# A change to a kernel

A Trainium2 kernel in raw Bass. Each change is traced through the code before it is run; then its result is given, and at the end why.

## The inputs

From the reference program:

~~~python
kernel_name = 'mk_vit_tower_cls_d1_tok_img768_r4_fcd72c'
~~~

The reference program's inputs, by name, type and shape:

~~~text
x: float32 [4, 3, 512, 192]
cls_tok: float32 [1, 1, 192]
L0_tok_freq_bands: float32 [6]
L0_tok_W: float32 [192, 6912]
L0_attn_w_qkv: float32 [192, 768]
L0_attn_temp: float32 [12, 1]
L0_attn_w_out: float32 [768, 192]
L0_attn_b_out: float32 [192]
L0_ffn_gate_w: float32 [8, 192]
L0_ffn_shared_gate: float32 [2, 768, 192]
L0_ffn_shared_up: float32 [2, 768, 192]
L0_ffn_shared_down: float32 [2, 192, 768]
L0_ffn_routed_gate: float32 [8, 768, 192]
L0_ffn_routed_up: float32 [8, 768, 192]
L0_ffn_routed_down: float32 [8, 192, 768]
~~~

## The kernel

This version passes the check below. Parts that the changes do not touch are left out, as marked.

~~~python
from contextlib import ExitStack, contextmanager
import numpy as np
import concourse.bass as bass
from concourse import mybir
F32 = mybir.dt.float32
F16 = mybir.dt.float16
I32 = mybir.dt.int32
U32 = mybir.dt.uint32
ALU = mybir.AluOpType
ACT = mybir.ActivationFunctionType
AX_X = mybir.AxisListType.X
B, SEQ, D = 4, 512, 192
P = 128
NX = B * SEQ
NT = NX // P + 1
CLS = NT - 1
T = NX + B
TPB = SEQ // P
KH = D // 2
BANDS = 6
VALS = 3 * D
XB = VALS // P
LEFT = VALS - XB * P
STEPS = XB * BANDS + BANDS // 2
HALF = NX // 2
HT_ = HALF // P
NH, DH = 12, 64
INNER = NH * DH
CH = INNER // P
HPC = P // DH
NE, NS = 8, 2
FF = 768
FC = FF // P
SLOT_TILES = (2 * T - NE) // P + NE
# ... lines 35 to 43 stand in the diff
COLS = 6
class Chain:
    def __init__(self, eng, sem):
        self.eng, self.sem, self.count, self.loops = eng, sem, 0, 0
    def __call__(self, ins):
        ins.then_inc(self.sem, 1)
# ... lines 50 to 52 left out
    def loop(self, trips, links):
        before = self.loops
        with self.eng.Fori(0, trips) as i:
            self.loops = before + i * links
            first = self.count
            yield i
            assert self.count == first + links, (self.count - first, links)
        self.loops = before
        self.count += links * (trips - 1)
def vit_tower(nc, x_t, freqs, w_tok, cls4, w_qkv, temp, w_out, b_out, gate_t, gu, sh_dn, ex_dn,
# ... lines 63 to 65 left out
    limit = nc.sbuf_base + nc.sbuf_bytes_remaining
    used = {}
    def at(name, shape, offset, dt=F32):
        size = -(-int(np.prod(shape[1:])) * (2 if dt == F16 else 4) // 32) * 32
        used[name] = nc.alloc_sbuf_tensor_at(name, shape, dt, offset=offset)
        assert offset + size <= limit, (name, offset + size, limit)
        return used[name], offset + size
    with ctx:
        o = base
        h_res, o = at("h_res", [P, NT, D], o)
        x16, _ = at("x16", [KH, 2, 2, T], o, F16)
        xn_t, o = at("xn_t", [KH, 2, T], o)
        ident, o = at("ident", [P, P], o)
        ones, o = at("ones", [P, P], o)
        tri, o = at("tri", [P, P], o)
# ... lines 81 to 84 left out
        gate_sb, o = at("gate_sb", [KH, 2, NE], o)
        iota_sb, o = at("iota_sb", [P, SLOT_TILES + NE], o)
        valid_sb, o = at("valid_sb", [P, NT], o)
        before, _ = at("before", [1, SLOT_TILES, NE], o)
        place, _ = at("place", [P, NT, NE], o)
        logit, o = at("logit", [P, NT, NE], o)
        mask, _ = at("mask", [P, NT, NE], o)
        score, o = at("score", [P, NT, NE], o)
        top, o = at("top", [P, NT, 8], o)
        total, _ = at("total", [P, NT, NE], o)
# ... lines 95 to 101 left out
        weight, o = at("weight", [P, 2, NT], o)
# ... lines 103 to 110 left out
        peak, o = at("peak", [P, 2], o)
        root, o = at("root", [P, 1], o)
# ... lines 113 to 143 stand in the diff
        scratch, o = at("scratch", [P, SEQ], o)
        w_out_b, o = at("w_out_b", [P, CH, D], o)
# ... lines 146 to 150 left out
        soft, o = at("soft", [NH, 4], o)
        dots, o = at("dots", [P, CH], o)
# ... lines 153 to 160 stand in the diff
        xn, _ = at("xn", [P, NT, D], xn_at)
        zeros, _ = at("zeros", [P, 4, D], xn_at)
        sh_dn_sb, sh16, sh_raw = [], [], []
        for i in range(NS):
            t_, o = at(f"sh_dn{i}", [P, FC, D], rest_at)
            sh_dn_sb.append(t_)
            sh_raw.append(at(f"sh_raw{i}", [KH, 2, 2 * FF], o + PIECE * 4)[0])
# ... lines 168 to 177 stand in the diff
        sx_t[0], o = at("sx_t0", [KH, 2, 2, P], o, F16)
# ... lines 179 to 191 stand in the diff
        def sem(name):
            return ctx.enter_context(nc.semaphore(name))
        s_const = sem("constants_loaded")
        s_x = [sem(f"x_{name}_loaded") for name in ("first_block", "half0", "half1")]
        s_wtok = [sem(f"w_tok_{name}_loaded") for name in ("first", "rest")]
# ... lines 197 to 204 left out
        s_used = sem("features_used")
# ... lines 206 to 212 left out
        s_xnt = sem("normalised_columns_ready")
        s_hb = sem("bias_added")
        s_q = sem("projection_ready")
        s_qe = sem("projection_evacuated")
        s_nl = sem("norm_weights_ready")
        s_lg = sem("logits_ready")
        s_mx = sem("logit_maximum_ready")
# ... lines 220 to 224 left out
        s_y = sem("attention_out_ready")
        s_ye = sem("attention_out_added")
        s_stage = [sem(f"weights_staged{i}") for i in range(2)]
        s_norm = sem("weight_norms_taken")
        s_peak = sem("weight_peak_ready")
        s_peakt = sem("weight_peak_moved")
# ... lines 231 to 237 stand in the diff
        s_mask = sem("mask_ready")
        s_cnt = sem("counts_ready")
# ... lines 240 to 242 left out
        s_shw = [sem(f"shared{i}_weights_loaded") for i in range(2)]
        s_exw = sem("expert_gate_up_loaded")
        s_exd = sem("expert_down_loaded")
        s_gu = sem("shared_gate_up_ready")
        s_silu = sem("shared_silu_ready")
        s_h = sem("shared_hidden_ready")
        s_dn = sem("shared_hidden_used")
        s_ya = sem("shared_out_added")
# ... lines 251 to 262 left out
        s_gat = [sem(f"rows_gathered{b}") for b in range(B + 1)]
        s_out = sem("out_stored")
        block = ctx.enter_context(nc.Block())
        def tile_rows(t):
            return P if t < CLS else B
        def columns(t):
            return slice(t * P, t * P + tile_rows(t))
        def tiles_of(group, last):
            own = [group * TPB + t for t in range(TPB)]
            return own + [CLS] if group == (B - 1 if last else 0) else own
# ... lines 273 to 279 stand in the diff
            return nc.vector.tensor_scalar(high, raw, w_up[0:KH], None, ALU.mult)
        def low_part(low, high, raw):
            return nc.vector.scalar_tensor_tensor(out=low, in0=raw, scalar=w_up[0:KH], in1=high, op0=ALU.mult, op1=ALU.subtract)
        @block.sync
        def _(sp):
# ... lines 285 to 309 left out
            for n in range(SLOT_TILES // 4):
                sp.dma_start(zero_rows[n], zeros[:]).then_inc(s_zeroed, 16)
            gu_flat = gu.rearrange("e k a n -> (e k a n)").rearrange("(p n) -> p n", p=P)
            for n in range(2):
                sp.dma_start(stage[:, n], gu_flat[:, n * NORM:(n + 1) * NORM]).then_inc(s_stage[n], 16)
            with sp.Fori(1, NORM_PIECES // 2) as i:
# ... lines 316 to 328 stand in the diff
            sp.wait_ge(s_ya, B + 2)
            sp.dma_start(sh_raw[1][:], gu[1]).then_inc(s_shw[1], 16)
            sp.dma_start(sh_dn_sb[1][:], sh_dn[1]).then_inc(s_shw[1], 16)
            with sp.Fori(0, SLOT_TILES // 2 - 1) as i:
                for n in range(2):
                    sp.wait_ge(s_xt, 2 * i + n + 1)
# ... lines 335 to 342 left out
        def _(pool):
            nc.gpsimd.memset(zeros[:], 0.0).then_inc(s_zero, 1)
            pool.wait_ge(s_attnw, 16 * 6)
            for g in range(B):
                pool.wait_ge(s_xn, g + 1)
# ... lines 348 to 353 stand in the diff
                    pool.wait_ge(s_xnt, NT + at_ + 1)
                    nc.gpsimd.tensor_tensor(x16[:, 1, :, columns(t)], cols_sb[:, at_ % COLS, :, 0:r], x16[:, 0, :, columns(t)],
                                            ALU.subtract).then_inc(s_xl, 1)
            pool.wait_ge(s_slot, 2)
            pool.wait_ge(s_zeroed, 16 * (SLOT_TILES // 4))
            for t in range(NT):
                r = tile_rows(t)
                for j in range(2):
# ... lines 362 to 377 stand in the diff
            for t in range(NT):
                r = tile_rows(t)
                for j in range(2):
                    nc.gpsimd.indirect_dma_start(
                        gat[0:r, j, t, :], None, slots_y,
                        bass.IndirectOffsetOnAxis(ap=slot[0:r, j, t:t + 1], axis=0)).then_inc(s_gat[t // TPB], 16)
        @block.scalar
        def _(act):
# ... lines 386 to 400 left out
            def deviations(n, group):
                act.wait_ge(s_var, n * B + group + 1)
                first, own = group * TPB, tiles_of(group, n == 1)
                ins = nc.scalar.activation(std[:, first:first + TPB], mean_var[:, first:first + TPB, 1], ACT.Sqrt, bias=eps_sb[:])
                if CLS in own:
                    ins = nc.scalar.activation(std[0:B, CLS:CLS + 1], mean_var[0:B, CLS, 1:2], ACT.Sqrt, bias=eps_sb[0:B])
                ins.then_inc(s_std, 1)
            def norm_columns(n, group):
                for j, t in enumerate(tiles_of(group, n == 1)):
                    r = tile_rows(t)
                    act.wait_ge(s_xnp, n * NT + order(n, group) + j + 1)
                    moved = ps[0:KH, bank(n, group, j), 0:2 * r].rearrange("p (k n) -> p k n", k=2)
                    if n == 0:
                        nc.scalar.copy(xn_t[:, :, columns(t)], moved).then_inc(s_xnt, 1)
                        continue
                    at_ = order(n, group) + j
                    if at_ >= COLS:
                        act.wait_ge(s_xl, at_ - COLS + 1)
                        act.wait_ge(s_rl, at_ - COLS + 1)
                    nc.scalar.mul(cols_sb[:, at_ % COLS, :, 0:r], moved, X_UP)
                    nc.scalar.mul(x16[:, 0, :, columns(t)], moved, X_UP).then_inc(s_xnt, 1)
# ... lines 422 to 455 left out
            norm_columns(0, 2)
            norm_columns(0, 3)
# ... lines 458 to 480 stand in the diff
                                     scale=gu_down[:]).then_inc(s_rs, 1)
            def hidden_columns(j, n):
                act.wait_ge(s_ht, j + 1)
                nc.scalar.copy(hid_t[n][:], ps[:, 6:8, :].rearrange("p a n -> p (a n)")[:, 0:FF].rearrange("p (c n) -> p c n", c=FC)).then_inc(s_hte, 1)
# ... lines 485 to 491 left out
            with act.Fori(1, SLOT_TILES // 2) as i:
                for n in range(2):
                    hidden_columns(2 * i + n - 1, 1 - n)
                    silu(2 * i + n, n)
                    store(2 * i + n - 1, 1 - n)
# ... lines 497 to 503 stand in the diff
            nc.vector.memset(half_pi[:], float(np.pi / 2))
            nc.vector.memset(eps_sb[:], EPS)
            nc.vector.memset(ones[:], 1.0).then_inc(s_used, RING)
            nc.vector.memset(std[:], 1.0).then_inc(s_feat, 2 * RING)
            nc.vector.memset(rstd[:], 1.0).then_inc(s_ye, 1)
# ... lines 509 to 534 left out
            def normalise(n, group):
                own = tiles_of(group, n == 1)
                dve.wait_ge(s_std, n * B + group + 1)
                first = group * TPB
                if CLS in own:
                    nc.vector.reciprocal(rstd[0:B, CLS:CLS + 1], std[0:B, CLS:CLS + 1])
                link(nc.vector.reciprocal(rstd[:, first:first + TPB], std[:, first:first + TPB]))
                for t in own:
                    r = tile_rows(t)
                    last = nc.vector.tensor_scalar(xn[0:r, t], h_res[0:r, t, :], mean_var[0:r, t, 0:1], rstd[0:r, t:t + 1],
                                                   ALU.subtract, ALU.mult)
                last.then_inc(s_xn, 1)
# ... lines 547 to 583 left out
            def norms(b):
                dve.wait_ge(s_qe, b * (CH + 1) + CH + 1)
                link(nc.vector.tensor_tensor(norm_sq[:], norm_sq[:], w_sq[:, bass.ds(b % 2, 1), :, SEQ].rearrange("p a c -> p (a c)"), ALU.add))
                link(nc.vector.tensor_scalar(norm_sq[:], norm_sq[:], 1e-24, None, ALU.max))
# ... lines 588 to 595 stand in the diff
                nc.vector.tensor_reduce(soft[:, 0:1], lg[:], AX_X, ALU.max, negate=True).then_inc(s_mx, 1)
                dve.wait_ge(s_exp, b + 1)
# ... lines 598 to 619 left out
            def attended(b):
                dve.wait_ge(s_y, b + 1)
                for t in range(TPB):
                    last = nc.vector.tensor_tensor(h_res[:, bass.ds(b * TPB + t, 1), :], y_tile(t).rearrange("p (a d) -> p a d", a=1),
                                                   h_res[:, bass.ds(b * TPB + t, 1), :], ALU.add)
                last.then_inc(s_ye, 1)
                dve.wait_ge(s_ye, b + 2)
                for t in range(TPB):
                    last = nc.vector.bn_stats(stats[:, bass.ds(b * TPB + t, 1)].rearrange("p a s -> p (a s)"),
                                              h_res[:, bass.ds(b * TPB + t, 1), :].rearrange("p a d -> p (a d)"))
                link(last)
            dve.wait_ge(s_hb, NT)
            norms(0)
            with link.loop(B - 1, 19 + 1) as b:
# ... lines 634 to 660 stand in the diff
            nc.vector.tensor_tensor(logit[:], lg_ps, over_experts(row[:, 0]), ALU.subtract).then_inc(s_rm, 1)
# ... lines 662 to 674 left out
            def picks():
# ... lines 676 to 683 left out
                for j in range(2):
                    last = nc.vector.tensor_tensor(weight[:, j], top[:, :, j], row[:, 0], ALU.mult)
                link(last)
# ... lines 687 to 693 stand in the diff
                link(last)
                link(nc.vector.tensor_tensor(place[:], total[:], place[:], ALU.subtract))
                link(nc.vector.tensor_tensor(place[:], place[:], in_tile, ALU.add))
                link(nc.vector.tensor_scalar(tiles_i[:], total[:, CLS], 1.0 / P, 0.5 - 0.5 / P, ALU.mult, ALU.add))
                link(nc.vector.tensor_copy(tiles_f[:, 0], tiles_i[:]))
                link(nc.vector.tensor_tensor_scan(tiles_f[:, 1], ones[:, 0:NE], tiles_f[:, 0], 0.0, ALU.mult, ALU.add))
                link(nc.vector.tensor_tensor(tiles_f[:, 2], tiles_f[:, 1], tiles_f[:, 0], ALU.subtract))
                link(nc.vector.tensor_scalar(tiles_f[:, 2], tiles_f[:, 2], float(P), None, ALU.mult))
            def slots():
# ... lines 703 to 708 left out
                link(nc.vector.tensor_tensor(before[:], tiles_f[0:1, 1:2].to_broadcast([1, SLOT_TILES, NE]),
# ... lines 710 to 761 stand in the diff
                moved = ps[0:KH, 3 * n, 0:2 * P].rearrange("p (k n) -> p k n", k=2)
                nc.vector.tensor_scalar(sx_t[n][:, 0], moved, X_UP, None, ALU.mult).then_inc(s_xte, 1)
                dve.wait_ge(s_xte, 2 * j + 1)
                nc.vector.scalar_tensor_tensor(out=sx_t[n][:, 1], in0=moved, scalar=X_UP, in1=sx_t[n][:, 0],
                                               op0=ALU.mult, op1=ALU.subtract).then_inc(s_xte, 1)
# ... lines 767 to 788 left out
            for n in range(2):
# ... lines 790 to 809 stand in the diff
            def tokens(step, r, w, first, last):
                for which in range(2):
                    pe.wait_ge(s_feat, 2 * RING + 2 * step + which + 1)
                    for j in range(HT_):
                        ins = mm(ps[:, j, 0:D], feat[r][:, which, j * P:(j + 1) * P], w(which),
# ... lines 815 to 817 left out
            for half in range(2):
# ... lines 819 to 826 left out
                with pe.Fori(1, XB) as c:
                    for k in range(BANDS):
                        tokens(half * STEPS + c * BANDS + k, k % RING,
                               lambda a: flat[:, bass.ds((c * BANDS + k) * 2 * D + a * D, D)], False, False)
# ... lines 831 to 842 stand in the diff
            def project(b, chunks):
                for c in chunks:
                    if c >= 2:
                        pe.wait_ge(s_qe, b * (CH + 1) + c - 1)
                    for k in range(2):
                        ins = mm(ps[:, c % 2, :], w_qkv_sb[:, k, c * P:(c + 1) * P], xn_t[:, k, bass.ds(b * SEQ, SEQ)],
# ... lines 849 to 856 left out
            def logits(b):
                pe.wait_ge(s_nl, b + 1)
                half_ = bass.ds(b % 2, 1)
                for c in range(CH):
                    mm(ps[0:NH, 3, :], norm_lhs[:, c], w_sq[:, half_, c, 0:SEQ], start=c == 0, stop=c == CH - 1)
# ... lines 862 to 870 stand in the diff
                    mm(ps[:, 6 + c % 2, :], spread_sb[:, c], pi[:, 0:SEQ], start=True, stop=True).then_inc(s_pb, 1)
            def attention_out(b):
                pe.wait_ge(s_wo, 2 * b + 2)
                pe.wait_ge(s_ye, b + 1)
                for c in range(CH):
                    for t in range(TPB):
                        ins = mm(y_tile(t), wp[:, c, t * P:(t + 1) * P], w_out_b[:, c], start=c == 0 and t % 2 == 0, stop=c == CH - 1,
                                 skip_group_check=True)
                ins.then_inc(s_y, 1)
# ... lines 880 to 895 left out
            with pe.Fori(0, B - 1) as b:
                logits(b)
                pe.wait_ge(s_qe, (b + 1) * (CH + 1))
                project(b + 1, range(CH // 2))
                spread_pi(b)
                project(b + 1, range(CH // 2, CH))
# ... lines 902 to 975 stand in the diff
            def slot_transposes(n, loads):
                pe.wait_ge(s_sxe[n], 16 * loads)
                for k in range(2):
                    ins = nc.tensor.transpose(ps[0:KH, 3 * n, k * P:(k + 1) * P], sx[:, n, k * KH:(k + 1) * KH], ident[:])
                ins.then_inc(s_xt, 1)
            def gate_up(n, e, parts):
# ... lines 982 to 989 stand in the diff
                pe.wait_ge(s_rh, j + 1)
                pe.wait_ge(s_rye, j + 1)
                for c in range(FC):
                    ins = nc.tensor.transpose(ps[:, 6 + c // 4, (c % 4) * P:(c % 4 + 1) * P], hid[:, n, c * P:(c + 1) * P], ident[:])
                ins.then_inc(s_ht, 1)
# ... lines 995 to 1016 left out
            last = SLOT_TILES - 1
            e = [expert_of(last - 1), expert_of(last)]
            routed(last, 1, e[1], e[0], None)
            hidden_transposes(last, 1)
# ... lines 1021 to 1030 stand in the diff
    full = w[:XB * P].reshape(XB, P, BANDS, 2, D).transpose(1, 0, 2, 3, 4).reshape(P, XB * BANDS, 2, D)
    left = w[XB * P:].reshape(LEFT, BANDS // 2, 2, 2, D).transpose(2, 0, 1, 3, 4).reshape(P, BANDS // 2, 2, D)
# ... lines 1033 to 1072 left out
~~~

## The check

Each version is built for the chip and then run in the instruction-level simulator with its race detector on. The run must end, and the outputs must be finite and agree with the reference within bounds. A version can fail by a data race, a semaphore race, a deadlock, NaN or inf, wrong values, a read of memory that it has not written, or a refusal by the build. The simulator fills memory that was never written with NaN and refuses most reads of bytes that still belong to an earlier tile.

## Change 1, to the kernel above

~~~diff
--- before.py
+++ after.py
@@ -35,9 +35,11 @@
 SLOTS = SLOT_TILES * P
 EPS = 1e-5
 RING = 3
+GU = 2 * 2 * FF
 PIECE = 512
-GU_PIECES = 2 * 2 * FF // PIECE
-GU = 2 * 2 * FF
+GU_PIECES = GU // PIECE
+ROW = 2 * FF
+PER_BLOCK = (2 * NE - 1) // (B - 1)
 X_UP = 4096.0
 NORM_PIECES = 2 * (XB - 1) * BANDS
 NORM = (NS + NE) * KH * GU // P // NORM_PIECES
@@ -113,31 +115,20 @@
         w_up, o = at("w_up", [P, 1], o)
         gu_down, o = at("gu_down", [P, 1], o)
         experts_at = o
-        down_at = experts_at + (NE * GU + PIECE) * 4
+        pad_at = experts_at + NE * GU * 4
+        down_at = pad_at + ROW * 4
         rest_at = down_at + NE * FC * D * 4
         o = experts_at
         x_sb, o = at("x_sb", [P, XB + 1, NX], o)
-        w_tok_sb, o = at("w_tok_sb", [P, STEPS, 2, D], o)
         feat = []
         for r in range(RING):
             t_, o = at(f"feat{r}", [P, 2, HALF], o)
             feat.append(t_)
         turns, o = at("turns", [P, HALF], o, I32)
         phase = []
-        for r in range(RING):
-            t_, o = at(f"phase{r}", [P, 2, HALF], o)
-            phase.append(t_)
-        freq_sb, o = at("freq_sb", [P, BANDS + BANDS // 2], o)
-        w_qkv_sb, o = at("w_qkv_sb", [KH, 2, INNER], o)
-        w_out_sb, o = at("w_out_sb", [P, CH, D], o)
-        heads_sb, o = at("heads_sb", [P, CH, NH], o)
-        spread_sb, o = at("spread_sb", [NH, CH, P], o)
-        temp_sb, o = at("temp_sb", [NH, 1], o)
-        bias_sb, o = at("bias_sb", [P, D], o)
-        stage, o = at("stage", [P, 2, NORM], o)
-        weight_norms, o = at("weight_norms", [P, NORM_PIECES], o)
-        assert o <= limit - NT * D * 4
-        o = experts_at
+        t_, phases_end = at("phase0", [P, 2, HALF], o)
+        phase.append(t_)
+        cols_sb, o = at("cols", [KH, COLS, 2, P], experts_at)
         w_sb, o = at("w_sb", [P, 2, CH, SEQ + 1], o)
         w_sq, o = at("w_sq", [P, 2, CH, SEQ + 1], o)
         wp, o = at("wp", [P, CH, SEQ + 1], o)
@@ -153,8 +144,24 @@
         cls_dots, o = at("cls_dots", [P, CH], o)
         neg_attn, o = at("neg_attn", [P, CH], o)
         wp_cls, o = at("wp_cls", [P, CH, B], o)
-        ex16 = nc.alloc_sbuf_tensor_at("ex16", [KH, NE * GU_PIECES * 2 * PIECE], F16, offset=experts_at)
-        ex_raw = nc.alloc_sbuf_tensor_at("ex_raw", [KH, NE, 2, 2 * FF], F32, offset=experts_at + PIECE * 4)
+        o = max(o, phases_end)
+        w_qkv_sb, o = at("w_qkv_sb", [KH, 2, INNER], o)
+        w_out_sb, o = at("w_out_sb", [P, CH, D], o)
+        heads_sb, o = at("heads_sb", [P, CH, NH], o)
+        spread_sb, o = at("spread_sb", [NH, CH, P], o)
+        temp_sb, o = at("temp_sb", [NH, 1], o)
+        bias_sb, o = at("bias_sb", [P, D], o)
+        assert o <= down_at
+        for r in range(1, RING):
+            t_, o = at(f"phase{r}", [P, 2, HALF], o)
+            phase.append(t_)
+        w_tok_sb, o = at("w_tok_sb", [P, STEPS, 2, D], o)
+        freq_sb, o = at("freq_sb", [P, BANDS + BANDS // 2], o)
+        stage, o = at("stage", [P, 2, NORM], o)
+        weight_norms, o = at("weight_norms", [P, NORM_PIECES], o)
+        assert o <= limit - NT * D * 4
+        ex16 = nc.alloc_sbuf_tensor_at("ex16", [KH, NE * GU * 2], F16, offset=experts_at)
+        ex_raw = nc.alloc_sbuf_tensor_at("ex_raw", [KH, NE, 2, 2 * FF], F32, offset=experts_at + ROW * 4)
         ex_dn_sb, o = at("ex_dn_sb", [P, NE, FC, D], down_at)
         assert o == rest_at
         xn_at = (limit - NT * D * 4) // 32 * 32
@@ -168,10 +175,8 @@
             t_, o = at(f"sh16_{i}", [KH, GU_PIECES, 2, PIECE], o, F16)
             sh16.append(t_)
         shared_end = o
-        cols_sb, _ = at("cols", [KH, COLS, 2, P], shared_end + PIECE * 4)
-        sh_silu, o = at("sh_silu", [P, 2, SEQ], o)
         sh_h, o = at("sh_h", [P, 2, SEQ], o)
-        assert o <= xn_at
+        assert max(o, shared_end + PIECE * 4) <= xn_at
         o = xn_at
         sx, o = at("sx", [P, 2, D], o)
         sx_t = [None, None]
@@ -179,13 +184,12 @@
         sx_t[1], o = at("sx_t1", [KH, 2, 2, P], o, F16)
         hid, o = at("hid", [P, 2, FF], o)
         sy, o = at("sy", [P, 2, D], o)
-        o = shared_end + PIECE * 4
+        o = pad_at
         hid_t = [None, None]
         hid_t[0], o = at("hid_t0", [P, FC, P], o)
         hid_t[1], o = at("hid_t1", [P, FC, P], o)
-        assert o <= xn_at
+        assert o <= down_at
         o = experts_at
-        sh_silu1, o = at("sh_silu1", [P, 2, SEQ], o)
         sh_h1, o = at("sh_h1", [P, 2, SEQ], o)
         gat, o = at("gat", [P, 2, NT, D], o)
         ps = ctx.enter_context(nc.psum_tensor("ps", [P, 8, 512], F32))
@@ -231,7 +235,8 @@
         s_root = sem("weight_root_ready")
         s_xl = sem("low_columns_ready")
         s_split = [sem(f"shared{i}_weights_split") for i in range(NS)]
-        s_exsplit = sem("expert_weights_split")
+        s_exhigh = sem("expert_high_parts_ready")
+        s_exlow = sem("expert_low_parts_ready")
         s_rl = sem("router_logits_ready")
         s_rm = sem("router_maximum_taken")
         s_re = sem("router_exp_ready")
@@ -273,7 +278,11 @@
         def order(n, group):
             return group * TPB + (group > 0 and n == 0)
         def bank(n, group, j):
-            return 4 + (order(n, group) + j) % 4
+            return 4 + (order(0, group) + j) % 4 if n == 0 else (order(1, group) + j) % 2
+        TRANSPOSED = (4, 2)
+        CLASS_UNIT = B * FC
+        def unit(s, b, c):
+            return s * (CLASS_UNIT + 1) + b * FC + c
         def y_tile(t, r=P):
             return ps[0:r, 4 + t // 2, (t % 2) * D:(t % 2 + 1) * D]
         def high_part(high, raw):
@@ -316,13 +325,15 @@
                 for n in range(2):
                     sp.wait_ge(s_norm, 2 * i + n - 1)
                     sp.dma_start(stage[:, n], gu_flat[:, bass.ds((2 * i + n) * NORM, NORM)]).then_inc(s_stage[n], 16)
-            sp.wait_ge(s_ye, B + 2)
+            sp.wait_ge(s_used, 2 * STEPS + RING)
+            sp.wait_ge(s_peak, 1)
             sp.dma_start(sh_raw[0][:], gu[0]).then_inc(s_shw[0], 16)
             sp.dma_start(sh_dn_sb[0][:], sh_dn[0]).then_inc(s_shw[0], 16)
             for e in range(NE):
+                sp.dma_start(ex_dn_sb[:, e], ex_dn[e]).then_inc(s_exd, 16)
+            sp.wait_ge(s_ye, B + 2)
+            for e in range(NE):
                 sp.dma_start(ex_raw[:, e], gu[NS + e]).then_inc(s_exw, 16)
-            for e in range(NE):
-                sp.dma_start(ex_dn_sb[:, e], ex_dn[e]).then_inc(s_exd, 16)
             sp.wait_ge(s_scat, 16 * 2 * NT)
             for n in range(2):
                 sp.dma_start(sx[:, n], slots_x[n * P:(n + 1) * P, :]).then_inc(s_sxe[n], 16)
@@ -348,6 +359,19 @@
                 for t in tiles_of(g, False):
                     r = tile_rows(t)
                     nc.gpsimd.tensor_tensor(h_res[0:r, t], h_res[0:r, t], bias_sb[0:r, :], ALU.add).then_inc(s_hb, 1)
+            def split_shared(i):
+                pool.wait_ge(s_shw[i], 32)
+                flat_raw = sh_raw[i][:].rearrange("p k n -> p (k n)")
+                for p in range(GU_PIECES):
+                    raw, (high, low) = flat_raw[:, p * PIECE:(p + 1) * PIECE], (sh16[i][:, p, 0], sh16[i][:, p, 1])
+                    nc.gpsimd.tensor_scalar(raw, raw, w_up[0:KH], None, ALU.mult).then_inc(s_split[i], 1)
+                    pool.wait_ge(s_split[i], 3 * p + 1)
+                    nc.gpsimd.tensor_copy(high, raw).then_inc(s_split[i], 1)
+                    pool.wait_ge(s_split[i], 3 * p + 2)
+                    nc.gpsimd.tensor_tensor(low, raw, high, ALU.subtract).then_inc(s_split[i], 1)
+                    pool.wait_ge(s_split[i], 3 * p + 3)
+            pool.wait_ge(s_nl, 1)
+            split_shared(0)
             for g in range(B):
                 for j, t in enumerate(tiles_of(g, True)):
                     at_, r = order(1, g) + j, tile_rows(t)
@@ -362,16 +386,7 @@
                     nc.gpsimd.indirect_dma_start(
                         slots_x, bass.IndirectOffsetOnAxis(ap=slot[0:r, j, t:t + 1], axis=0),
                         xn[0:r, t, :], None).then_inc(s_scat, 16)
-            pool.wait_ge(s_shw[1], 32)
-            flat_raw = sh_raw[1][:].rearrange("p k n -> p (k n)")
-            for p in range(GU_PIECES):
-                raw, (high, low) = flat_raw[:, p * PIECE:(p + 1) * PIECE], (sh16[1][:, p, 0], sh16[1][:, p, 1])
-                nc.gpsimd.tensor_scalar(raw, raw, w_up[0:KH], None, ALU.mult).then_inc(s_split[1], 1)
-                pool.wait_ge(s_split[1], 3 * p + 1)
-                nc.gpsimd.tensor_copy(high, raw).then_inc(s_split[1], 1)
-                pool.wait_ge(s_split[1], 3 * p + 2)
-                nc.gpsimd.tensor_tensor(low, raw, high, ALU.subtract).then_inc(s_split[1], 1)
-                pool.wait_ge(s_split[1], 3 * p + 3)
+            split_shared(1)
             for n in range(2):
                 pool.wait_ge(s_rst[n], 16 * (SLOT_TILES // 2))
             pool.wait_ge(s_ry, SLOT_TILES)
@@ -458,23 +473,38 @@
             with act.Fori(0, B - 1) as b:
                 exponentials(b)
                 attention_columns(b + 1)
+            for g in range(B - 1):
+                deviations(1, g)
             exponentials(B - 1)
-            for g in range(B):
-                deviations(1, g)
-                if g >= 1:
-                    norm_columns(1, g - 1)
+            for g in range(B - 1):
+                norm_columns(1, g)
+            deviations(1, B - 1)
             norm_columns(1, B - 1)
             act.wait_ge(s_rm, 1)
             nc.scalar.activation(score[:], logit[:], ACT.Exp, scale=1.0 / X_UP).then_inc(s_re, 1)
-            def shared(s, silu):
-                def block_(first, n):
-                    for c in range(FC):
-                        act.wait_ge(s_gu, first + c + 1)
-                        nc.scalar.activation(silu[:, c % 2, 0:n], ps[:, 2 * (c % 2), 0:n], ACT.Silu, scale=gu_down[:]).then_inc(s_silu, 1)
-                with act.Fori(0, B) as b:
-                    block_((s * (B + 1) + b) * FC, SEQ)
-                block_((s * (B + 1) + B) * FC, B)
-            shared(0, sh_silu)
+            def silu_chunk(u, c, hidden):
+                act.wait_ge(s_gu, u + 1)
+                act.wait_ge(s_dn, u + 1)
+                nc.scalar.activation(hidden[:, c % 2], ps[:, 2 * (c % 2), :], ACT.Silu, scale=gu_down[:]).then_inc(s_silu, 1)
+            def silu_class(u, hidden):
+                act.wait_ge(s_gu, u + 1)
+                act.wait_ge(s_dn, u + 1)
+                nc.scalar.activation(hidden[:, 0, 0:FC * B], ps[:, 0, 0:FC * B], ACT.Silu, scale=gu_down[:]).then_inc(s_silu, 1)
+            raw_flat = ex_raw[:].rearrange("p e k n -> p (e k n)")
+            def high_part(p):
+                act.wait_ge(s_exlow, p)
+                nc.scalar.activation(ex16[:, bass.ds(p * (2 * ROW), ROW)], raw_flat[:, bass.ds(p * ROW, ROW)], ACT.Copy,
+                                     scale=w_up[0:KH]).then_inc(s_exhigh, 1)
+            for c in range(FC):
+                silu_chunk(unit(0, 0, c), c, sh_h)
+            act.wait_ge(s_exw, 16 * NE)
+            with act.Fori(1, B) as b:
+                for c in range(FC):
+                    silu_chunk(unit(0, b, c), c, sh_h)
+                    if c < PER_BLOCK:
+                        high_part((b - 1) * PER_BLOCK + c)
+            high_part(2 * NE - 1)
+            silu_class(CLASS_UNIT, sh_h)
             def silu(j, n):
                 act.wait_ge(s_rg, j + 1)
                 nc.scalar.activation(hid[:, n, :], ps[:, 3 * n:3 * n + 3, :].rearrange("p a n -> p (a n)")[:, 0:FF], ACT.Silu,
@@ -497,7 +527,10 @@
             hidden_columns(SLOT_TILES - 1, 1)
             store(SLOT_TILES - 1, 1)
             act.wait_ge(s_ry, SLOT_TILES)
-            shared(1, sh_silu1)
+            with act.Fori(0, B) as b:
+                for c in range(FC):
+                    silu_chunk(unit(1, b, c), c, sh_h1)
+            silu_class(unit(1, B, 0), sh_h1)
         @block.vector
         def _(dve):
             link = Chain(dve, s_dchain)
@@ -588,8 +621,9 @@
                 link(nc.vector.reciprocal(inv_sq[:], norm_sq[:]))
                 nc.vector.tensor_tensor(norm_lhs[:], heads_sb[:], inv_sq[:].rearrange("p (c a) -> p c a", a=1).to_broadcast([P, CH, NH]),
                                         ALU.mult).then_inc(s_nl, 1)
-            def attend(b):
+            def attend(b, meanwhile=lambda: None):
                 w = w_sb[:, bass.ds(b % 2, 1)].rearrange("p a c n -> p (a c) n")
+                meanwhile()
                 dve.wait_ge(s_lg, b + 1)
                 nc.vector.tensor_scalar(lg[:, 0:SEQ], ps[0:NH, 3, :], temp_sb[:], None, ALU.mult)
                 link(nc.vector.tensor_scalar(lg[:, SEQ:SEQ + 1], ps[0:NH, 2, 32:33], temp_sb[:], None, ALU.mult))
@@ -634,27 +668,20 @@
                 attend(b)
                 norms(b + 1)
                 attended(b)
-            attend(B - 1)
-            attended(B - 1)
             for g in range(B - 1):
                 deviation_inputs(1, g)
+            def second_norms():
+                for g in range(B - 1):
+                    normalise(1, g)
+            attend(B - 1, second_norms)
+            attended(B - 1)
             dve.wait_ge(s_y, B + 1)
-            nc.vector.tensor_tensor(h_res[0:B, CLS, :], ps[0:B, 0, 0:D], h_res[0:B, CLS, :], ALU.add).then_inc(s_ye, 1)
+            nc.vector.tensor_tensor(h_res[0:B, CLS, :], ps[0:B, 6, 0:D], h_res[0:B, CLS, :], ALU.add).then_inc(s_ye, 1)
             dve.wait_ge(s_ye, B + 2)
             deviation_inputs(1, B - 1)
-            for g in range(B):
-                normalise(1, g)
-            dve.wait_ge(s_shw[0], 32)
-            flat_raw = sh_raw[0][:].rearrange("p k n -> p (k n)")
-            for p in range(GU_PIECES):
-                raw, (high, low) = flat_raw[:, p * PIECE:(p + 1) * PIECE], (sh16[0][:, p, 0], sh16[0][:, p, 1])
-                link(high_part(high, raw))
-                last = low_part(low, high, raw)
-                if p < GU_PIECES - 1:
-                    link(last)
-            last.then_inc(s_split[0], 1)
+            normalise(1, B - 1)
             dve.wait_ge(s_rl, NT)
-            lg_ps = ps[:, 3, 0:NT * NE].rearrange("p (t e) -> p t e", e=NE)
+            lg_ps = ps[:, 2, 0:NT * NE].rearrange("p (t e) -> p t e", e=NE)
             def over_experts(x):
                 return x.rearrange("p (t a) -> p t a", a=1).to_broadcast([P, NT, NE])
             link(nc.vector.tensor_reduce(row[:, 0], lg_ps, AX_X, ALU.max))
@@ -687,7 +714,7 @@
             def places():
                 dve.wait_ge(s_cnt, 1)
                 in_tile = ps[:, 6, 0:NT * NE].rearrange("p (t e) -> p t e", e=NE)
-                of_tile = ps[:, 7, 0:NT * NE].rearrange("p (t e) -> p t e", e=NE)
+                of_tile = ps[:, 6, NT * NE:2 * NT * NE].rearrange("p (t e) -> p t e", e=NE)
                 link(nc.vector.tensor_copy(place[:], of_tile))
                 for e in range(NE):
                     last = nc.vector.tensor_tensor_scan(total[:, :, e], ones[:, 0:NT], place[:, :, e], 0.0, ALU.mult, ALU.add)
@@ -710,52 +737,51 @@
                                              iota_sb[0:1, 0:SLOT_TILES].rearrange("p (t a) -> p t a", a=1).to_broadcast([1, SLOT_TILES, NE]), ALU.is_le))
                 link(nc.vector.tensor_reduce(expert_f[:], before[:], AX_X, ALU.add))
                 nc.vector.tensor_scalar(expert_i[:], expert_f[:], float(NE - 1), None, ALU.min).then_inc(s_te, 1)
-            def hidden_chunk(nth, c, n, silu, hidden):
-                dve.wait_ge(s_silu, nth * FC + c + 1)
-                dve.wait_ge(s_dn, nth * FC + c + 1)
-                nc.vector.scalar_tensor_tensor(out=hidden[:, c % 2, 0:n], in0=ps[:, 2 * (c % 2) + 1, 0:n], scalar=gu_down[:],
-                                               in1=silu[:, c % 2, 0:n], op0=ALU.mult, op1=ALU.mult).then_inc(s_h, 1)
-            def shared_out(nth, b, own):
-                dve.wait_ge(s_dn, nth * FC + FC + 2)
-                for t in range(own):
-                    if own == 1:
-                        h, y = h_res[0:B, CLS, :], y_tile(0, B)
-                    else:
-                        h, y = h_res[:, bass.ds(b * TPB + t, 1), :], y_tile(t).rearrange("p (a d) -> p a d", a=1)
-                    last = nc.vector.scalar_tensor_tensor(out=h, in0=y, scalar=1.0 / NS, in1=h, op0=ALU.mult, op1=ALU.add)
+            def low_part(p):
+                dve.wait_ge(s_exhigh, p + 1)
+                nc.vector.scalar_tensor_tensor(out=ex16[:, bass.ds(p * (2 * ROW) + ROW, ROW)], in0=raw_flat[:, bass.ds(p * ROW, ROW)],
+                                               scalar=w_up[0:KH], in1=ex16[:, bass.ds(p * (2 * ROW), ROW)],
+                                               op0=ALU.mult, op1=ALU.subtract).then_inc(s_exlow, 1)
+            def hidden_chunk(u, c, hidden):
+                dve.wait_ge(s_silu, u + 1)
+                nc.vector.scalar_tensor_tensor(out=hidden[:, c % 2], in0=ps[:, 2 * (c % 2) + 1, :], scalar=gu_down[:],
+                                               in1=hidden[:, c % 2], op0=ALU.mult, op1=ALU.mult).then_inc(s_h, 1)
+            def hidden_class(u, hidden):
+                dve.wait_ge(s_silu, u + 1)
+                nc.vector.scalar_tensor_tensor(out=hidden[:, 0, 0:FC * B], in0=ps[:, 1, 0:FC * B], scalar=gu_down[:],
+                                               in1=hidden[:, 0, 0:FC * B], op0=ALU.mult, op1=ALU.mult).then_inc(s_h, 1)
+            def shared_out(s, b):
+                dve.wait_ge(s_dn, unit(s, b, FC) + 2)
+                for t in range(TPB):
+                    h = h_res[:, bass.ds(b * TPB + t, 1), :]
+                    last = nc.vector.scalar_tensor_tensor(out=h, in0=y_tile(t).rearrange("p (a d) -> p a d", a=1), scalar=1.0 / NS, in1=h,
+                                                          op0=ALU.mult, op1=ALU.add)
                 last.then_inc(s_ya, 1)
+            def shared_out_class(s):
+                dve.wait_ge(s_dn, unit(s, B, 0) + 3)
+                nc.vector.scalar_tensor_tensor(out=h_res[0:B, CLS, :], in0=ps[0:B, 2, 0:D], scalar=1.0 / NS, in1=h_res[0:B, CLS, :],
+                                               op0=ALU.mult, op1=ALU.add).then_inc(s_ya, 1)
+            raw_flat = ex_raw[:].rearrange("p e k n -> p (e k n)")
             for c in range(FC):
-                hidden_chunk(0, c, SEQ, sh_silu, sh_h)
+                hidden_chunk(c, c, sh_h)
                 if c == 0:
                     best_scores()
                 if c == 1:
                     best_experts()
                 if c == 2:
                     picks()
-                if c == 4:
-                    places()
-            shared_out(0, 0, TPB)
+            shared_out(0, 0)
+            places()
             slots()
-            raw_flat = ex_raw[:].rearrange("p e k n -> p (e k n)")
-            per_block = NE * GU_PIECES // (B - 1)
-            dve.wait_ge(s_exw, 16 * NE)
-            with link.loop(B - 1, 2 * per_block - 1) as i:
+            with dve.Fori(1, B) as b:
                 for c in range(FC):
-                    hidden_chunk(i + 1, c, SEQ, sh_silu, sh_h)
-                    for p in range(c * per_block // FC, (c + 1) * per_block // FC):
-                        at_ = i * (per_block * PIECE) + p * PIECE
-                        raw = raw_flat[:, bass.ds(at_, PIECE)]
-                        high, low = ex16[:, bass.ds(at_ * 2, PIECE)], ex16[:, bass.ds(at_ * 2 + PIECE, PIECE)]
-                        link(high_part(high, raw))
-                        last = low_part(low, high, raw)
-                        if p < per_block - 1:
-                            link(last)
-                last.then_inc(s_exsplit, 1)
-                dve.wait_ge(s_exsplit, i + 1)
-                shared_out(i + 1, i + 1, TPB)
-            for c in range(FC):
-                hidden_chunk(B, c, B, sh_silu, sh_h)
-            shared_out(B, 0, 1)
+                    hidden_chunk(unit(0, b, c), c, sh_h)
+                    if c < PER_BLOCK:
+                        low_part((b - 1) * PER_BLOCK + c)
+                shared_out(0, b)
+            low_part(2 * NE - 1)
+            hidden_class(CLASS_UNIT, sh_h)
+            shared_out_class(0)
             dve.wait_ge(s_scat, 16 * 2 * NT)
             def slot_columns(j, n):
                 dve.wait_ge(s_xt, j + 1)
@@ -790,20 +816,26 @@
                 dve.wait_ge(s_rst[n], 16 * (SLOT_TILES // 2 - 1))
                 routed_out(SLOT_TILES - 2 + n, n)
             dve.wait_ge(s_ry, SLOT_TILES)
-            for b in range(B + 1):
-                own = [b * TPB + t for t in range(TPB)] if b < B else [CLS]
-                n = SEQ if b < B else B
+            def combine(b, own, j):
+                if j == 0:
+                    dve.wait_ge(s_gat[b], 16 * 2 * len(own))
+                for t in own:
+                    r = tile_rows(t)
+                    last = nc.vector.scalar_tensor_tensor(out=h_res[0:r, t], in0=gat[0:r, j, t], scalar=weight[0:r, j, t:t + 1],
+                                                          in1=h_res[0:r, t], op0=ALU.mult, op1=ALU.add)
+                link(last)
+            for b in range(B):
+                own = [b * TPB + t for t in range(TPB)]
                 for c in range(FC):
-                    hidden_chunk(B + 1 + b, c, n, sh_silu1, sh_h1)
-                    if c == 2:
-                        dve.wait_ge(s_gat[b], 16 * 2 * len(own))
+                    hidden_chunk(unit(1, b, c), c, sh_h1)
                     if c in (2, 4):
-                        for t in own:
-                            r, j = tile_rows(t), c // 2 - 1
-                            last = nc.vector.scalar_tensor_tensor(out=h_res[0:r, t], in0=gat[0:r, j, t], scalar=weight[0:r, j, t:t + 1],
-                                                                  in1=h_res[0:r, t], op0=ALU.mult, op1=ALU.add)
-                        link(last)
-                shared_out(B + 1 + b, b, len(own))
+                        combine(b, own, c // 2 - 1)
+                if b == B - 1:
+                    combine(B, [CLS], 0)
+                    combine(B, [CLS], 1)
+                shared_out(1, b)
+            hidden_class(unit(1, B, 0), sh_h1)
+            shared_out_class(1)
         @block.tensor
         def _(pe):
             mm = nc.tensor.matmul
@@ -831,12 +863,12 @@
                 for k in range(BANDS // 2):
                     s = XB * BANDS + k
                     tokens(half * STEPS + s, k % RING, lambda a: w_tok_sb[:, s, a], False, k == BANDS // 2 - 1)
-            def transposed_tokens(n, group):
+            def transposed_tokens(n, group, part=slice(None)):
                 pe.wait_ge(s_xn, n * B + group + 1)
-                for j, t in enumerate(tiles_of(group, n == 1)):
+                for j, t in list(enumerate(tiles_of(group, n == 1)))[part]:
                     r, at_ = tile_rows(t), order(n, group) + j
-                    if at_ >= 4:
-                        pe.wait_ge(s_xnt, n * NT + at_ - 3)
+                    if at_ >= TRANSPOSED[n]:
+                        pe.wait_ge(s_xnt, n * NT + at_ - TRANSPOSED[n] + 1)
                     for k in range(2):
                         ins = nc.tensor.transpose(ps[0:KH, bank(n, group, j), k * r:(k + 1) * r], xn[0:r, t, k * KH:(k + 1) * KH], ident[0:r, 0:r])
                     ins.then_inc(s_xnp, 1)
@@ -862,9 +894,9 @@
                 for c in range(CH):
                     ins = mm(ps[0:NH, 2, 32:33], norm_lhs[:, c], w_sq[:, half_, c, SEQ:SEQ + 1], start=c == 0, stop=c == CH - 1)
                 ins.then_inc(s_lg, 1)
-            def spread_pi(b):
+            def spread_pi(b, chunks=range(CH)):
                 pe.wait_ge(s_pi, b + 1)
-                for c in range(CH):
+                for c in chunks:
                     if c >= 2:
                         pe.wait_ge(s_pbe, b * CH + c - 1)
                     mm(ps[:, 3, 2 * c:2 * c + 2], spread_sb[:, c], pi[:, SEQ:SEQ + 2], start=True, stop=True)
@@ -902,74 +934,89 @@
                 pe.wait_ge(s_mx, b + 1)
                 project_class(b + 1)
                 attention_out(b)
-            logits(B - 1)
-            spread_pi(B - 1)
-            attention_out(B - 1)
-            for c in range(CH):
-                ins = mm(ps[0:B, 0, 0:D], wp_cls[:, c], w_out_sb[:, c], start=c == 0, stop=c == CH - 1)
-            ins.then_inc(s_y, 1)
             def router_logits(group):
                 own = tiles_of(group, True)
                 pe.wait_ge(s_xnt, NT + order(1, group) + len(own))
                 for t in own:
                     r = tile_rows(t)
                     for k in range(2):
-                        ins = mm(ps[0:r, 3, t * NE:(t + 1) * NE], cols_sb[:, t % COLS, k, 0:r],
+                        ins = mm(ps[0:r, 2, t * NE:(t + 1) * NE], cols_sb[:, t % COLS, k, 0:r],
                                  gate_sb[:, k], start=k == 0, stop=k == 1)
                     ins.then_inc(s_rl, 1)
-            pe.wait_ge(s_ye, B + 2)
+            logits(B - 1)
+            pe.wait_ge(s_qe, B * (CH + 1))
             transposed_tokens(1, 0)
-            for g in range(1, B):
-                transposed_tokens(1, g)
-                router_logits(g - 1)
+            for c in range(CH):
+                spread_pi(B - 1, [c])
+                transposed_tokens(1, 1 + c // TPB, slice(c % TPB, c % TPB + 1))
+            pe.wait_ge(s_mx, B)
+            router_logits(0)
+            transposed_tokens(1, 2, slice(CH - TPB, TPB))
+            router_logits(1)
+            attention_out(B - 1)
+            for c in range(CH):
+                ins = mm(ps[0:B, 6, 0:D], wp_cls[:, c], w_out_sb[:, c], start=c == 0, stop=c == CH - 1)
+            ins.then_inc(s_y, 1)
+            router_logits(2)
+            transposed_tokens(1, B - 1)
             router_logits(B - 1)
-            def shared_gate_up(nth, c, s, tok, n):
+            def gate_up_products(s, c, u, tok, out):
+                piece, at_ = divmod(u * FF + c * P, PIECE)
+                for k in range(2):
+                    for w, x in ((0, 0), (0, 1), (1, 0)):
+                        ins = mm(out, sh16[s][:, k * (GU_PIECES // 2) + piece, w, at_:at_ + P], x16[:, x, k, tok],
+                                 start=k == w == x == 0, stop=k == w == 1)
+                return ins
+            def shared_gate_up(s, b, c, tok):
                 if c >= 2:
-                    pe.wait_ge(s_h, nth * FC + c - 1)
+                    pe.wait_ge(s_h, unit(s, b, c) - 1)
                 for u in range(2):
-                    piece, at_ = divmod(u * FF + c * P, PIECE)
-                    for k in range(2):
-                        for w, x in ((0, 0), (0, 1), (1, 0)):
-                            ins = mm(ps[:, 2 * (c % 2) + u, 0:n], sh16[s][:, k * (GU_PIECES // 2) + piece, w, at_:at_ + P],
-                                     x16[:, x, k, tok], start=k == w == x == 0, stop=k == w == 1)
+                    ins = gate_up_products(s, c, u, tok, ps[:, 2 * (c % 2) + u, :])
                 ins.then_inc(s_gu, 1)
-            def shared_down(nth, c, s, n, hidden):
-                pe.wait_ge(s_h, nth * FC + c + 1)
+            def shared_down(s, b, c, hidden):
+                pe.wait_ge(s_h, unit(s, b, c) + 1)
                 if c == 0:
-                    pe.wait_ge(s_ya, nth + 1)
-                for t in range(-(-n // P)):
-                    r = min(P, n - t * P)
-                    ins = mm(y_tile(t, r), hidden[:, c % 2, t * P:t * P + r], sh_dn_sb[s][:, c], start=c == 0 and t % 2 == 0, stop=c == FC - 1,
+                    pe.wait_ge(s_ya, s * (B + 1) + b + 1)
+                for t in range(TPB):
+                    ins = mm(y_tile(t), hidden[:, c % 2, t * P:(t + 1) * P], sh_dn_sb[s][:, c], start=c == 0 and t % 2 == 0, stop=c == FC - 1,
                              skip_group_check=True)
                 ins.then_inc(s_dn, 1)
-            def shared_block(nth, s, tok, n, hidden):
-                shared_gate_up(nth, 0, s, tok, n)
+            def shared_block(s, b, hidden):
+                tok = bass.ds(b * SEQ, SEQ)
+                pe.wait_ge(s_h, unit(s, b, 0))
+                shared_gate_up(s, b, 0, tok)
                 for c in range(1, FC):
-                    shared_gate_up(nth, c, s, tok, n)
-                    shared_down(nth, c - 1, s, n, hidden)
-                shared_down(nth, FC - 1, s, n, hidden)
-            pe.wait_ge(s_split[0], 1)
+                    shared_gate_up(s, b, c, tok)
+                    shared_down(s, b, c - 1, hidden)
+                shared_down(s, b, FC - 1, hidden)
+            def shared_class(s, hidden):
+                for u in range(2):
+                    for c in range(FC):
+                        ins = gate_up_products(s, c, u, slice(NX, T), ps[:, u, c * B:(c + 1) * B])
+                ins.then_inc(s_gu, 1)
+                pe.wait_ge(s_h, unit(s, B, 0) + 1)
+                for c in range(FC):
+                    ins = mm(ps[0:B, 2, 0:D], hidden[:, 0, c * B:(c + 1) * B], sh_dn_sb[s][:, c], start=c == 0, stop=c == FC - 1)
+                ins.then_inc(s_dn, 1)
+            pe.wait_ge(s_split[0], 3 * GU_PIECES)
             pe.wait_ge(s_xl, NT)
-            shared_gate_up(0, 0, 0, slice(0, SEQ), SEQ)
+            shared_gate_up(0, 0, 0, slice(0, SEQ))
             pe.wait_ge(s_rm, 1)
             for c in range(1, FC):
-                shared_gate_up(0, c, 0, slice(0, SEQ), SEQ)
-                shared_down(0, c - 1, 0, SEQ, sh_h)
-                if c == 4:
-                    pe.wait_ge(s_mask, 1)
-                    masks = mask[:].rearrange("p t e -> p (t e)")
-                    mm(ps[:, 6, 0:NT * NE], tri[:], masks, start=True, stop=True)
-                    mm(ps[:, 7, 0:NT * NE], ones[:], masks, start=True, stop=True).then_inc(s_cnt, 1)
-            shared_down(0, FC - 1, 0, SEQ, sh_h)
+                shared_gate_up(0, 0, c, slice(0, SEQ))
+                shared_down(0, 0, c - 1, sh_h)
+            pe.wait_ge(s_mask, 1)
+            masks = mask[:].rearrange("p t e -> p (t e)")
+            mm(ps[:, 6, 0:NT * NE], tri[:], masks, start=True, stop=True)
+            mm(ps[:, 6, NT * NE:2 * NT * NE], ones[:], masks, start=True, stop=True).then_inc(s_cnt, 1)
+            shared_down(0, 0, FC - 1, sh_h)
             with pe.Fori(1, B) as b:
-                pe.wait_ge(s_h, b * FC)
-                shared_block(b, 0, bass.ds(b * SEQ, SEQ), SEQ, sh_h)
-            pe.wait_ge(s_h, B * FC)
-            shared_block(B, 0, slice(NX, T), B, sh_h)
+                shared_block(0, b, sh_h)
+            shared_class(0, sh_h)
             pe.wait_ge(s_ya, B + 2)
             pe.wait_ge(s_te, 1)
             pe.wait_ge(s_exd, 16 * NE)
-            pe.wait_ge(s_exsplit, B - 1)
+            pe.wait_ge(s_exlow, 2 * NE)
             dn_flat = ex_dn_sb[:].rearrange("p e c d -> p (e c d)")
             def expert_of(j):
                 return pe.value_load(expert_i[0:1, bass.ds(j, 1)], min_val=0, max_val=NE - 1)
@@ -982,8 +1029,8 @@
                 for q in parts:
                     for k in range(2):
                         for x, w in ((0, 0), (0, 1), (1, 0)):
-                            at_ = ((k * (GU_PIECES // 2) + q) * 2 + w) * PIECE
-                            ins = mm(ps[:, 3 * n + q, :], sx_t[n][:, x, k], ex16[:, bass.ds(e * (2 * GU) + at_, PIECE)],
+                            at_ = (k * 2 + w) * ROW + q * 512
+                            ins = mm(ps[:, 3 * n + q, :], sx_t[n][:, x, k], ex16[:, bass.ds(e * (2 * GU) + at_, 512)],
                                      start=k == w == x == 0, stop=k == x == 1)
                 return ins
             def hidden_transposes(j, n):
@@ -1021,10 +1068,8 @@
             down(last, 1, e[1])
             pe.wait_ge(s_split[1], 3 * GU_PIECES)
             with pe.Fori(0, B) as b:
-                pe.wait_ge(s_h, (B + 1 + b) * FC)
-                shared_block(B + 1 + b, 1, bass.ds(b * SEQ, SEQ), SEQ, sh_h1)
-            pe.wait_ge(s_h, (2 * B + 1) * FC)
-            shared_block(2 * B + 1, 1, slice(NX, T), B, sh_h1)
+                shared_block(1, b, sh_h1)
+            shared_class(1, sh_h1)
 def _layouts(i):
     f = i["L0_tok_freq_bands"]
     w = i["L0_tok_W"].reshape(D, VALS, 2, BANDS).transpose(1, 3, 2, 0)
~~~

### Trace

1. Hunks in order.
 - Constants: ROW = 1536, GU_PIECES = 6, PER_BLOCK = 15 // 3 = 5.
 - Layout: a 6144-byte pad before `down_at`; `cols` moves to `experts_at`; the projection weights follow `max(o, phases_end)`, and `phase1`, `phase2`, `w_tok_sb`, `stage` come after them; `sh_silu` is gone; `hid_t` goes to the pad.
 - Semaphores: `s_exsplit` becomes `s_exhigh` and `s_exlow`.
 - `bank`: second-norm transposes use banks 0 and 1 with depth `TRANSPOSED[1]` = 2; `unit` is added.
 - SP: shared weights 0 and the expert down weights load earlier.
 - Pool: `split_shared(0)` is placed before the low columns.
 - ACT: deviations and `norm_columns(1, ...)` are reordered; expert high parts join the shared blocks.
 - DVE: second norms run inside `attend(B - 1)`; router logits are read from bank 2; `low_part` is per row; class tokens form one unit.
 - PE: transposes interleave with `spread_pi`; router logits and class products change; expert addressing is by ROW.

2. Layout. `cols` is 6*2*128*4 = 6144 bytes, exactly ROW*4, so it ends where `ex_raw` begins. `ex_raw` ends at `experts_at` + 98304 + 6144 = `down_at`. x_sb 40960 + feat 24576 + turns 4096 + phase0 8192 = 77824; the six weight buffers add 14912, giving 92736, below 104448 on that branch. The attention branch includes omitted sizes and cannot be totalled.

3. In-place split. High part p writes slot p, which held raw row p-1, and `act.wait_ge(s_exlow, p)` covers that reader. Raw row p is in slot p+1, untouched until `low_part(p)` completes. Rows are 3*5 + 1 = 16, and the PE waits for `2 * NE` = 16. Address `(k * 2 + w) * ROW + q * 512` plus `e * 2 * GU` matches row 2e+k, half w. Slot 0 overlaps `cols`, whose readers are finished through `s_rm` and the PE's `s_xl` wait.

4. Do the early SP loads hit live data? Expert down and shared 0 bytes overlap `phase2`, `w_tok_sb`, `freq_sb`, `stage` and `weight_norms`. The waits are `s_used` at 2*27+3 = 57 and `s_peak` at 1. The `s_used` increments are omitted, so the 57 cannot be confirmed from printed lines. The `ex_raw` load still waits for `s_ye` 6, after the class output.

5. Banks 0 and 1 for transposes. `pe.wait_ge(s_qe, B * (CH + 1))` = 28 requires every projection evacuated first. Writing `x16` over `xn_t` is also behind this, since ACT waits for `s_xnp` from those transposes. Tile at_ and tile at_-2 share a bank; the wait `NT + at_ - 1` is exactly the evacuation of tile at_-2. Bank reuse is ordered.

6. Bank 2 for router logits holds the class logit in column 32. `pe.wait_ge(s_mx, B)` comes after the DVE copy of it into `lg`. That reader is closed.

7. Do the reordered engines start? DVE finishes `deviation_inputs(1, 0..2)`, ACT then runs `deviations(1, 0..2)`, and DVE runs `normalise(1, 0..2)`, raising `s_xn` to 7. Next DVE takes `s_lg` 4 and raises `s_mx`; ACT runs `exponentials(B - 1)` and enters `norm_columns(1, 0)`. No cycle up to this point.

8. PE transposes against the column ring. `s_xnt` stands at NT = 17 after the first norm. The exact waits on it leave no room for an initial value.
 - `transposed_tokens(1, 0)`: at_ 0, 1 without a wait; at_ 2 waits for 18, at_ 3 for 19.
 - Loop c = 0..3: group 1, at_ 4, 5, 6, 7, waiting for 20, 21, 22, 23.
 - c = 4: `1 + c // TPB` = 2, slice(0, 1), so at_ = 8, waiting for 17 + 8 - 2 + 1 = 24.
 - c = 5: at_ = 9, waiting for 25.
 - Only after this loop come `pe.wait_ge(s_mx, B)` and `router_logits(0)`.

9. Can ACT bring `s_xnt` to 24? Its increments are one per tile: tiles 0..5 give 18..23. Tile 6 would give 24, but at_ = 6 >= COLS = 6, so `act.wait_ge(s_rl, at_ - COLS + 1)` needs `s_rl` >= 1. The only printed increment of `s_rl` is `ins.then_inc(s_rl, 1)` in `router_logits`. DVE waits for exactly NT before reading all NT logits, so it counts tiles from zero.

10. Could anything else release it? `router_logits(0)` is later in PE program order than the wait at c = 4, and one engine's instruction stream does not pass a blocked wait. The old order was transposes of group 1 (highest at_ 7, wait NT + 4), then `router_logits(0)`, then group 2; there the PE supplied `s_rl` before needing tile 6. The new depth of two plus six interleaved tiles breaks this. The cycle is: PE at at_ 8 waits for `s_xnt` 24; ACT at tile 6 waits for `s_rl` 1; `s_rl` 1 needs the PE past at_ 8. No timing avoids it.

11. Pool side of the same ring: ACT also waits for `s_xl` >= 1. Pool does `split_shared(0)` first, after `s_nl` 1 and `s_shw[0]` 32, both independent of the second norm. It would reach tile 0 at `s_xnt` 18, so `s_xl` arrives. It does not help `s_rl`.

12. Remaining places. DVE in `attend(B - 1)` needs the spread products for c = 4 and 5; c = 4 is issued before the blocked transpose, c = 5 is not, so DVE stalls too. SP stalls at `s_ye` 6. In the later shared blocks, `s_h` waits of `unit - 1` match two chunks back, and the class unit's `s_dn` + 3 counts its own down product; no nearer fault appears.

13. Weighing: the PE/ACT cycle is met in the last attention block, before any expert or shared work, and is certain on every schedule. Open points are the omitted `s_used` counts and attention buffer sizes, which rank below it. The forecast is a hang with PE waiting for `s_xnt` 24 and ACT for `s_rl` 1.

Verdict before the run: it deadlocks (chance of passing: 3 in 100).

### Result

The version deadlocked.

~~~text
DeadlockException: Deadlock detected!
simulate(): machine quiescent with 26 timeline(s) still parked — deadlock:
  core 0 I-1186: parked on SemWait { wait: SyncWait { sync_type: semaphore, id: 147, ant_name: Some("router_logits_ready"), wait_mode: sem_ge_imm, wait_value: Some(1), wait_reg: None }, receive_overhead_ns: 8 }
  core 0 I-221: parked on SemWait { wait: SyncWait { sync_type: semaphore, id: 135, ant_name: Some("attention_out_added"), wait_mode: sem_ge_imm, wait_value: Some(6), wait_reg: None }, receive_overhead_ns: 0 }
  core 0 I-2262: parked on SemWait { wait: SyncWait { sync_type: semaphore, id: 131, ant_name: Some("pi_spread"), wait_mode: sem_ge_imm, wait_value: Some(24), wait_reg: None }, receive_overhead_ns: 7 }
  core 0 I-353: parked on SemWait { wait: SyncWait { sync_type: semaphore, id: 122, ant_name: Some("normalised_columns_ready"), wait_mode: sem_ge_imm, wait_value: Some(24), wait_reg: None }, receive_overhead_ns: 35 }
[cut]
~~~

## Trying a fix

Steps 8 to 10 found it: ACT is I-1186 at `router_logits_ready` 1; I-353 at `normalised_columns_ready` 24 is, by its number between SP's and ACT's, Pool, whose tile 6 waits for the same value as the PE's at_ 8. `pi_spread` 24 and `attention_out_added` 6 follow. A repair can issue `router_logits(0)` after the transpose at_ 7 and before at_ 8, keeping its `s_mx` wait.

~~~diff
--- before.py
+++ after.py
@@ -948,8 +948,9 @@
             transposed_tokens(1, 0)
             for c in range(CH):
+                if c == TPB:
+                    pe.wait_ge(s_mx, B)
+                    router_logits(0)
                 spread_pi(B - 1, [c])
                 transposed_tokens(1, 1 + c // TPB, slice(c % TPB, c % TPB + 1))
-            pe.wait_ge(s_mx, B)
-            router_logits(0)
             transposed_tokens(1, 2, slice(CH - TPB, TPB))
             router_logits(1)
~~~

`router_logits(0)` needs `s_xnt` 21, already passed at at_ 7, and raises `s_rl` to 4, enough for tiles 6 to 9. The transposes at_ 8 to 11 need at most tile 9; `router_logits(1)` and `router_logits(2)` then free the rest in time. `s_mx` B likely precedes the spread, so it adds no cycle. The main risk is a fault in the expert split or class units, which the first run never reached. Chance of passing: 77 in 100.

The patched version passed the check.

The run confirms that the cycle is gone and that no fault showed in the expert split or the class units; the patched version was not run on a chip. The patch cures the fault and moves only chunks 4 and 5 of the spread, each with its interleaved transpose, behind `router_logits(0)`. "after the transpose at_ 7" is too narrow: the call needs `s_xnt` 21, tile 3, so it could stand earlier in the loop. That `s_mx` precedes the spread rests on left-out lines, but the printed start of `attend` shows that `s_mx` B needs only `s_lg` from `logits(B - 1)` and the second norms, and no spread product, so the wait adds no cycle.

## Why change 1 failed

The rule comes from the code: a queue cannot deliver an increment that sits behind its own blocked wait. Before the change, transpose depth 4 kept the highest wait ahead of `router_logits(0)` at NT + 4 = 21, the evacuation of tile 3, which needs no freed ring slot. A chip would hang too (not run); the hang-debugging page of the Trainium skill lists unsatisfiable semaphore waits as a cause.

The trace in hindsight. Steps 8 to 10 decided it and hold. Step 12's prediction that DVE and SP also stall is borne out by the message. Step 4 is inexact in calling the `s_used` increments omitted: the one of RING is printed at the memset of `ones`, and the rest are left out. Step 2 rested on omitted attention buffer sizes; the build succeeded, which settles the printed layout asserts. The patched version keeps the early loads and passes, so the simulator found no fault in the `s_used` wait. Step 13 goes too far with "before any expert or shared work": the early loads and `split_shared(0)` do not wait for the second norm, as step 11 says of the split, and can run before the cycle is met.

To carry over. When a change interleaves producer work ahead of the consumer that frees a ring, compute for each producer wait which ring slot its increment needs, and check that the freeing instruction neither follows that wait on the same queue nor depends on it through another queue. Here a transpose depth of 2 with `COLS` = 6 allows at most 8 tiles before the first `router_logits`.
